# A change to a kernel

A Trainium2 kernel in raw Bass. Each change is traced through the code before it is run; then its result is given, and at the end why.

## The inputs

From the reference program:

~~~python
kernel_name = 'mk_vit_tower_d1_tok_img768_r4_696f25'
~~~

The reference program's inputs, by name, type and shape:

~~~text
x: float32 [2, 3, 64, 64]
L0_tok_W0: float32 [64, 48]
L0_tok_b0: float32 [64]
L0_tok_W1: float32 [64, 192]
L0_tok_b1: float32 [64]
L0_tok_W2: float32 [64, 768]
L0_tok_b2: float32 [64]
L0_tok_Wf: float32 [192, 192]
L0_tok_bf: float32 [192]
L0_tok_idx0: int32 [4096]
L0_tok_idx1: int32 [1024]
L0_tok_idx2: int32 [256]
L0_attn_Wq: float32 [192, 192]
L0_attn_bq: float32 [192]
L0_attn_Wk: float32 [192, 192]
L0_attn_bk: float32 [192]
L0_attn_Wv: float32 [192, 192]
L0_attn_bv: float32 [192]
L0_ffn_router_w: float32 [8, 192]
L0_ffn_w1: float32 [8, 192, 768]
L0_ffn_b1: float32 [8, 768]
L0_ffn_w2: float32 [8, 768, 192]
L0_ffn_b2: float32 [8, 192]
~~~

## The kernel

This version passes the check below. Parts that the changes do not touch are left out, as marked.

~~~python
import numpy as np
import concourse.bass as bass
from concourse import mybir
from contextlib import ExitStack
BATCH, CHANNELS, IMAGE = 2, 3, 64
GROUP = 16
EMBED, LEVELS = 64, 3
MODEL = EMBED * LEVELS
EXPERTS, HIDDEN = 8, 768
SEQ = IMAGE * IMAGE // GROUP
TOKENS = BATCH * SEQ
PATCHES = [4096, 1024, 256]
LEVEL_TOKENS = [n // GROUP for n in PATCHES]
FEATURES = [3, 12, 48]
P = 128
LOW = 256
GATHER_ROWS = 48
B1 = 64
ROWS = B1 + GATHER_ROWS
PICKS = sum(PATCHES)
START = [PATCHES[1] + PATCHES[2], PATCHES[2], 0]
TOKEN_TILES = TOKENS // P
C0, C1 = P, MODEL - P
# ... lines 24 to 28 left out
NH = HIDDEN // 2
EPS = 1e-5
K_LOW = 0
K_HIGH = K_LOW + 2
K_TOKEN = K_HIGH + LEVELS
K_HALF = K_TOKEN + TOKEN_TILES
K_ROW = K_HALF + TOKEN_TILES
K_LOWER = K_ROW + 1
K_SIGN = K_LOWER + 1
K_IDENT = K_SIGN + 2
K_TRI = K_IDENT + P
K_IOTA = K_TRI + P
K_UP1 = K_IOTA + P
K_UP2 = K_UP1 + SEQ
K_END = K_UP2 + SEQ
A_Q, A_K, A_V, A_R = 0, MODEL + 1, 2 * (MODEL + 1), 3 * MODEL + 2
A_END = A_R + EXPERTS
def build(nc, xt, idx, we, fuse, bf, attn, w1, b1, w2, b2, consts, out):
    F, R, I32, U32, U8, BF = (mybir.dt.float32, mybir.dt.float32r, mybir.dt.int32, mybir.dt.uint32,
                              mybir.dt.uint8, mybir.dt.bfloat16)
    ALU, ACT, AX = mybir.AluOpType, mybir.ActivationFunctionType, mybir.AxisListType
    ctx = ExitStack()
    with ctx:
        def sb(name, shape, dt=F):
            return ctx.enter_context(nc.sbuf_tensor(name, shape, dt))
        def sem(name):
            return ctx.enter_context(nc.semaphore(name))
        z2_dram = nc.dram_tensor("z2_dram", (TOKENS, XG), F).ap()
        K = sb("K", [P, K_END])
        ident, tri, iota = K[:, K_IDENT:K_TRI], K[:, K_TRI:K_IOTA], K[:, K_IOTA:K_UP1]
# ... lines 59 to 65 left out
        probs = cut(old_picks, 0, TOKEN_TILES, SEQ)
        probs_t = cut(old_picks, 1024, TOKEN_TILES, 2, P)
        qt0 = cut(old_picks, 2048, TOKENS)
        qt1 = cut(old_picks, 2560, TOKENS)[0:C1 + 1]
        v_sb = cut(old_picks, 3072, TOKEN_TILES, MODEL)
# ... lines 71 to 73 left out
        ebias = fuse_sb[:, LEVELS * MODEL:LEVELS * (MODEL + 1)]
        t12 = sb("t12", [B1, 2, P])
        cat = sb("cat", [P, LEVELS, SEQ])
        bf_sb = sb("bf_sb", [P, MODEL])
# ... lines 78 to 80 left out
        wv0, wv1 = attn0[:, A_V:A_R], attn1[:, A_V:A_R]
        rw0, rw1 = attn0[:, A_R:A_END], attn1[0:C1, A_R:A_END]
        qk0, qk1 = sb("qk0", [C0, MODEL + 1]), sb("qk1", [C1 + 1, MODEL + 1])
        h = sb("h", [P, TOKEN_TILES, MODEL])
        stats = sb("stats", [P, TOKEN_TILES, 6])
        mv = sb("mv", [P, TOKEN_TILES, 2])
        vareps = sb("vareps", [P, TOKEN_TILES])
        rstd = sb("rstd", [P, TOKEN_TILES])
        z = sb("z", [P, TOKEN_TILES, MODEL])
        zt0, zt1 = sb("zt0", [C0, TOKENS]), sb("zt1", [C1 + 1, TOKENS])
        nmax = sb("nmax", [P, TOKEN_TILES])
        esum = sb("esum", [P, TOKEN_TILES])
        rsum = sb("rsum", [P, TOKEN_TILES])
        h2 = sb("h2", [P, TOKEN_TILES, MODEL])
        b2_sb = sb("b2_sb", [EXPERTS, MODEL])
# ... lines 96 to 128 left out
        before = sb("before", [P, TABLE, EXPERTS])
# ... lines 130 to 135 left out
        b1_raw, b1_rows = sb("b1_raw", [P, NH]), sb("b1_rows", [P, NH], R)
# ... lines 137 to 147 left out
        with ExitStack() as raw:
            w1_0_raw = raw.enter_context(nc.sbuf_tensor("w1_0_raw", [C0, EXPERTS * HIDDEN], F))
            w1_1_raw = raw.enter_context(nc.sbuf_tensor("w1_1_raw", [P, EXPERTS * HIDDEN], F))
        w1_0_low = sb("w1_0_low", [C0, EXPERTS * HIDDEN], R)
        w1_1 = sb("w1_1", [P, EXPERTS * HIDDEN], R)
        with ExitStack() as front:
            def fsb(name, shape, dt=F):
                return front.enter_context(nc.sbuf_tensor(name, shape, dt))
            xtab = fsb("xtab", [P, 2 * LEVELS, ROWS])
            xtab_hi = fsb("xtab_hi", [P, 2 * LEVELS, ROWS], R)
            xtab_lo = fsb("xtab_lo", [P, 2 * LEVELS, ROWS], R)
            onehot = fsb("onehot", [P, 2, 2, 512], R)
# ... lines 160 to 166 stand in the diff
        hid = sb("hid", [P, HIDDEN])
        hid_t = sb("hid_t", [P, FK, P])
        bank = [ctx.enter_context(nc.psum_tensor(f"bank{i}", [P, 512], F)) for i in range(8)]
# ... lines 170 to 188 stand in the diff
        payload_ready, table_psum, table_ready = sem("payload_ready"), sem("table_psum"), sem("table_ready")
        comb_ready, comb_psum, comb_sb, init_psum, init_sb = (sem("comb_ready"), sem("comb_psum"), sem("comb_sb"),
                                                              sem("init_psum"), sem("init_sb"))
        w1_high_ready, w1_0_low_ready, w1_1_ready = sem("w1_high_ready"), sem("w1_0_low_ready"), sem("w1_1_ready")
        x_high = sem("x_high")
        b1_cleared, b1_in, b1_ready = sem("b1_cleared"), sem("b1_in"), sem("b1_ready")
        out_stored = sem("out_stored")
        column_ready, scatter_column_ready = sem("column_ready"), sem("scatter_column_ready")
        xt_psum, xt_copied = sem("xt_psum"), sem("xt_copied")
        gather_done = [sem(f"gather_done{i}") for i in range(2)]
        up_psum, gelu_done, ht_psum, ht_act, ht_dve = (sem("up_psum"), sem("gelu_done"), sem("ht_psum"),
                                                       sem("ht_act"), sem("ht_dve"))
# ... lines 201 to 219 stand in the diff
                for dst, rows in ((w1_0_raw[:, at], slice(0, C0)), (w1_1_raw[0:C1, at], slice(C0, MODEL)),
                                  (w1_1_raw[C1:P, at], slice(C0, MODEL))):
                    sp.dma_start(dst.rearrange("p (e f) -> p e f", e=2), w1e[rows, :, :]).then_inc(w1_in, 16)
            for e in range(0, EXPERTS, 2):
                sp.dma_start(w2_sb[:, e * FK * MODEL:(e + 2) * FK * MODEL].rearrange("p (k c) -> p k c", c=MODEL),
                             w2[e:e + 2, :, :].rearrange("e (k p) c -> p (e k) c", p=P)).then_inc(w2_in, 16)
            for t in range(TOKEN_TILES):
                sp.wait_ge(z2_ready, t + 1)
                rows = slice(t * P, (t + 1) * P)
                sp.dma_start(z2_dram[rows, 0:MODEL], z2[:, t, :]).then_inc(z2_stored, 16)
                sp.dma_start(z2_dram[rows, MODEL:XG], z2[:, t, C0:MODEL]).then_inc(z2_stored, 16)
            for b in range(BATCH):
                sp.wait_ge(init_sb, b + 1)
                sp.dma_start(out.rearrange("(t p) c -> p t c", p=P)[:, 2 * b:2 * b + 2, :],
                             out_init[:, 2 * b:2 * b + 2, :]).then_inc(out_stored, 16)
            sp.wait_ge(out_stored, 16 * BATCH)
        @block.gpsimd
        def _(pool):
            for level in (2, 1, 0):
                highs, f = GATHER_ROWS // FEATURES[level], FEATURES[level]
                src = we[level].rearrange("f g e -> f (g e)")
                for b in range(BATCH):
                    dst = we_sb[B1 * b:B1 * b + GATHER_ROWS, level, :, :].rearrange("r g e -> r (g e)")
                    pool.dma_start(dst, src if highs == 1 else src[None, :, :].to_broadcast(
# ... lines 244 to 262 stand in the diff
                nc.gpsimd.indirect_dma_start(
                    out=xg[par][:, :], out_offset=None, in_=z2_dram,
                    in_offset=bass.IndirectOffsetOnAxis(gi_col[par][:, 0:1].bitcast(U32), 0)
                ).then_inc(gather_done[par], 16)
            def scatter_column(j, par):
                nc.gpsimd.tensor_copy(si_col[par][:, :], sidx[:, bass.ds(j, 1)]).then_inc(scatter_column_ready, 1)
            def scatter(par):
                nc.gpsimd.indirect_dma_start(
                    out=out, out_offset=bass.IndirectOffsetOnAxis(si_col[par][:, 0:1].bitcast(U32), 0),
                    in_=ys[par][:, :], in_offset=None, bounds_check=TOKENS - 1, oob_is_err=False,
                    compute_op=ALU.add).then_inc(scatter_done, 16)
# ... lines 274 to 276 left out
            pool.wait_ge(z2_stored, 16 * 2 * TOKEN_TILES)
# ... lines 278 to 287 left out
            pool.wait_ge(out_stored, 16 * BATCH)
# ... lines 289 to 309 left out
            waited()
            pool.wait_ge(gather_done[1], 16 * ((used + 1) // 2))
            waited()
        @block.scalar
        def _(act):
# ... lines 315 to 321 stand in the diff
            act.dma_start(b2_sb[:, :], b2).then_inc(misc_in, 16)
            act.wait_ge(b1_cleared, 1)
            for n in range(2):
                for part in range(2):
                    row = 64 * n + 32 * part
                    act.dma_start(b1_raw[row:row + EXPERTS, :], b1[:, n * NH:(n + 1) * NH]).then_inc(b1_in, 16)
            act.wait_ge(qk_psum, 1)
            nc.scalar.mul(qk0[:, :], bank[6][0:C0, 256:257 + MODEL], float(MODEL) ** -0.5).then_inc(qk_sb, 1)
            nc.scalar.mul(qk1[:, :], bank[7][0:C1 + 1, 256:257 + MODEL], float(MODEL) ** -0.5).then_inc(qk_sb, 1)
            for n, (rows, col, k) in enumerate(((LEVEL_TOKENS[2], EMBED, 1), (LEVEL_TOKENS[1], 0, 0))):
                act.wait_ge(tok_psum, n + 1)
                for b in range(BATCH):
                    nc.scalar.copy(t12[0:rows, k, EMBED * b:EMBED * (b + 1)],
                                   bank[2 + b][0:rows, col:col + EMBED]).then_inc(tok_sb, 1)
            act.wait_ge(wf_in, 16 * 3)
            for level in (2, 1):
                act.wait_ge(cat_psum, 3 - level)
# ... lines 339 to 380 stand in the diff
                for n in range(2):
                    act.wait_ge(up_psum, products + n + 1)
                    last = nc.scalar.activation(hid[:, n * NH:(n + 1) * NH], bank[2 * par + n][:, 0:NH], ACT.Gelu)
                last.then_inc(gelu_done, 1)
            gelu(0, 0)
            act.wait_ge(expert_ready, 1)
            used = act.value_load(tiles_used[0:1, 0:1], min_val=2 * TOKENS // P, max_val=SLOT_TILES)
            with act.Fori(0, (SLOT_TILES + 1) // 2) as i:
                for par in range(2):
                    j = 2 * i + par
                    with act.If(j < used):
                        act.wait_ge(ht_psum, j + 1)
                        nc.scalar.copy(hid_t[:, 0:FK // 2, :], bank[4][:, 0:NH]).then_inc(ht_act, 1)
# ... lines 394 to 397 left out
        def _(dve):
            chain = [0]
            def link(ins):
                chain[0] += 1
                ins.then_inc(dv, 1)
                dve.wait_ge(dv, chain[0])
            nc.vector.memset(ones_b[:, :], 1.0).then_inc(ones_ready, 1)
            nc.vector.memset(zt1[C1:C1 + 1, :], 1.0).then_inc(gp_set, 1)
            nc.vector.memset(b1_raw[:, :], 0.0).then_inc(b1_cleared, 1)
# ... lines 407 to 410 left out
            nc.vector.tensor_tensor(xtab_lo[:, :, :], xtab[:, :, :], xtab_hi[:, :, :].bitcast(F),
                                    ALU.subtract).then_inc(xtab_ready, 1)
            dve.wait_ge(k_in, 16)
            def make_onehot(n):
                level, col, width, piece = pieces[n]
                dve.wait_ge(pick_in[piece], 16)
                if n >= 2:
                    dve.wait_ge(picked_psum, n - 1)
                for k in range(2):
                    nc.vector.tensor_scalar(onehot[:, n % 2, k, 0:width], pick_bytes[:, col:col + width, 0],
                                            K[:, K_LOW + k:K_LOW + k + 1], None,
                                            ALU.is_equal).then_inc(onehot_ready, 1)
            def mask_high(n):
                level, col, width, piece = pieces[n]
                dve.wait_ge(picked_psum, n + 1)
                nc.vector.scalar_tensor_tensor(
                    out=gathered[0:ROWS, col:col + width], in0=pick_bytes[0:ROWS, col:col + width, 1],
                    scalar=K[0:ROWS, K_HIGH + level:K_HIGH + level + 1], in1=bank[n % 2][0:ROWS, 0:width],
                    op0=ALU.is_equal, op1=ALU.mult).then_inc(picked_sb, 1)
            make_onehot(0)
            for n in range(1, len(pieces)):
# ... lines 432 to 463 stand in the diff
                    at = slice(e * HIDDEN, (e + 1) * HIDDEN)
# ... lines 465 to 502 stand in the diff
                last = nc.vector.max(top[:, t, :], logits[:, t, :])
            link(last)
            nc.vector.tensor_tensor(gap[:, :], top[:, :, 1], top[:, :, 0], ALU.subtract).then_inc(gap_ready, 1)
            for t in range(TOKEN_TILES):
                last = nc.vector.max_index(topi[:, t, :], top[:, t, :], logits[:, t, :])
            link(last)
            link(nc.vector.tensor_copy(topf[:, :, :], topi[:, :, 0:2].rearrange("p t c -> p c t")))
            for c in range(2):
                last = nc.vector.tensor_tensor(
                    chosen[:, c, :, :], iota[:, None, 0:EXPERTS].to_broadcast([P, TOKEN_TILES, EXPERTS]),
                    topf[:, c, :, None].to_broadcast([P, TOKEN_TILES, EXPERTS]), ALU.is_equal)
            link(last)
            nc.vector.tensor_tensor(member[:, :, :], chosen[:, 0, :, :], chosen[:, 1, :, :],
                                    ALU.add).then_inc(member_ready, 1)
# ... lines 517 to 524 left out
            nc.vector.tensor_tensor(comb[:, :, :], comb[:, :, :], comb2[:, :, :], ALU.add).then_inc(comb_ready, 1)
# ... lines 526 to 552 left out
            nc.vector.tensor_tensor(in_row[:, :, :], iota[:, None, :].to_broadcast([P, 8, P]),
                                    slot_row[:, :, None].to_broadcast([P, 8, P]), ALU.is_equal).then_inc(payload_ready, 1)
# ... lines 555 to 563 left out
            nc.vector.tensor_scalar(gidx[:, :], token_psum, 1.0, 0.0, ALU.subtract, ALU.max).then_inc(gidx_ready, 1)
# ... lines 565 to 568 left out
            nc.vector.tensor_scalar(sidx[:, :], sidxf[:, :], 1.0, None, ALU.subtract).then_inc(table_ready, 1)
            def copy_rows(j, par):
                nc.vector.tensor_copy(pick_b1[par][:, :], is_expert[:, bass.ds(j, 1)].to_broadcast([P, P]))
                nc.vector.tensor_copy(x0_high[par][:, :], bank[6][:, 0:P])
                nc.vector.tensor_scalar(x1_high[par][:, :], bank[6][:, P:2 * P], K[:, K_SIGN:K_SIGN + 1], None,
                                        ALU.mult).then_inc(x_high, 1)
# ... lines 575 to 577 left out
                nc.vector.scalar_tensor_tensor(
                    out=x1_low[par][:, :], in0=bank[6][:, P:2 * P], scalar=K[:, K_SIGN:K_SIGN + 1],
                    in1=x1_high[par][:, :].bitcast(F), op0=ALU.mult, op1=ALU.subtract).then_inc(xt_copied, 1)
            for b in range(BATCH):
                dve.wait_ge(init_psum, b + 1)
                nc.vector.tensor_tensor(out_init[:, 2 * b:2 * b + 2, :],
                                        bank[2 + b][:, 0:2 * MODEL].rearrange("p (t c) -> p t c", t=2),
                                        h2[:, 2 * b:2 * b + 2, :], ALU.add).then_inc(init_sb, 1)
# ... lines 586 to 590 left out
            with dve.Fori(0, (SLOT_TILES + 1) // 2) as i:
                for par in range(2):
                    j = 2 * i + par
                    with dve.If(j < used):
# ... lines 595 to 601 left out
                        nc.vector.tensor_scalar(ys[par][:, :], bank[7][:, 0:MODEL], slot_w[:, bass.ds(j, 1)], None,
                                                ALU.mult).then_inc(y_ready, 1)
# ... lines 604 to 606 left out
        def _(pe):
            def keep_warm(n, bank_n):
                for _ in range(n):
                    nc.tensor.matmul(bank[bank_n][:, :], ones_b[:, 0:P], ones_b[:, :], start=True, stop=True)
# ... lines 611 to 620 left out
            def pick(n):
                level, col, width, piece = pieces[n]
                if n >= 2:
                    pe.wait_ge(picked_sb, n - 1)
                for k in range(2):
                    pe.wait_ge(onehot_ready, 2 * n + k + 1)
                    for part, tab in enumerate((xtab_hi, xtab_lo)):
                        last = nc.tensor.matmul(bank[n % 2][0:ROWS, 0:width], tab[:, 2 * level + k, :],
# ... lines 629 to 643 stand in the diff
                        r = slice(B1 * b, B1 * b + GATHER_ROWS)
                        c = START[0] + g * SEQ
                        last = nc.tensor.matmul(bank[4 + b][B1 * b:B1 * b + EMBED, 0:SEQ], we_sb[r, 0, g, :],
# ... lines 647 to 747 stand in the diff
            pe.wait_ge(member_ready, 1)
            memb = member[:, :, :].rearrange("p t e -> p (t e)")
            nc.tensor.matmul(bank[4][:, 0:32], tri_b[:, :], memb, start=True, stop=False, skip_group_check=True)
            for t in range(1, TOKEN_TILES):
                nc.tensor.matmul(bank[4][:, EXPERTS * t:32], ones_b[:, 0:P], memb[:, 0:32 - EXPERTS * t],
# ... lines 753 to 759 left out
            for t in range(TOKEN_TILES):
                last = nc.tensor.transpose(bank[1][0:EXPERTS, P * t:P * (t + 1)], comb[:, t, :], ident)
            last.then_inc(comb_psum, 1)
            keep_warm(8, 7)
            pe.wait_ge(payload_ready, 1)
            for c in range(2 * TOKEN_TILES):
                last = nc.tensor.matmul(bank[5][:, 0:3 * TABLE], in_row[:, c, :],
                                        payload[:, c, :, :].rearrange("p v t -> p (v t)"),
                                        start=(c == 0), stop=(c == 2 * TOKEN_TILES - 1))
            last.then_inc(table_psum, 1)
            pe.wait_ge(comb_sb, 1)
            for t in range(TOKEN_TILES):
                last = nc.tensor.matmul(bank[2 + t // 2][:, MODEL * (t % 2):MODEL * (t % 2 + 1)],
                                        comb_t[:, P * t:P * (t + 1)], b2_sb[:, :], start=True, stop=True)
                if t % 2:
                    last.then_inc(init_psum, 1)
            def transpose_rows(par):
                nc.tensor.transpose(bank[6][:, 0:P], xg[par][:, 0:C0], ident)
                nc.tensor.transpose(bank[6][:, P:2 * P], xg[par][:, C0:XG], ident).then_inc(xt_psum, 1)
            def up_biases(par):
                for n in range(2):
                    r = slice(64 * n, 64 * n + 32 + EXPERTS)
                    nc.tensor.matmul(bank[2 * par + n][:, 0:NH], pick_b1[par][r, :], b1_rows[r, :],
                                     start=True, stop=False)
            def up(e, par, n):
                at = bass.ds(e * HIDDEN + n * NH, NH)
# ... lines 786 to 803 left out
            pe.wait_ge(w1_1_ready, EXPERTS)
# ... lines 805 to 807 left out
            pe.wait_ge(b1_ready, 1)
# ... lines 809 to 842 left out
def kernel(**inputs):
# ... lines 844 to 848 left out
    for level, p in enumerate((1, 2, 4)):
# ... lines 850 to 856 left out
    for level in range(LEVELS):
# ... lines 858 to 863 left out
    for col, name in ((A_Q, "q"), (A_K, "k")):
# ... lines 865 to 875 left out
    for level, col in ((1, K_UP1), (2, K_UP2)):
        n = LEVEL_TOKENS[level]
        pos = np.clip((np.arange(SEQ, dtype=np.float32) + 0.5) * (n / SEQ) - 0.5, 0.0, n - 1)
        lo = np.floor(pos).astype(int)
        hi = np.minimum(lo + 1, n - 1)
# ... lines 881 to 885 left out
    for level in range(LEVELS):
# ... lines 887 to 905 left out
~~~

## The check

Each version is built for the chip and then run in the instruction-level simulator with its race detector on. The run must end, and the outputs must be finite and agree with the reference within bounds. A version can fail by a data race, a semaphore race, a deadlock, NaN or inf, wrong values, a read of memory that it has not written, or a refusal by the build. The simulator fills memory that was never written with NaN and refuses most reads of bytes that still belong to an earlier tile.

## Change 1, to the kernel above

~~~diff
--- before.py
+++ after.py
@@ -160,7 +160,7 @@
             gathered = fsb("gathered", [P, PICKS])
             we_sb = fsb("we_sb", [P, LEVELS, GROUP, EMBED])
         w1_0_high = sb("w1_0_high", [C0, EXPERTS * HIDDEN], R)
-        w1_1_high = sb("w1_1_high", [P, 2, HIDDEN], R)
+        w1_1_high = sb("w1_1_high", [P, 3, HIDDEN], R)
         z2 = sb("z2", [P, TOKEN_TILES, MODEL])
         z2t0, z2t1 = sb("z2t0", [C0, TOKENS]), sb("z2t1", [C1, TOKENS])
         in_row = sb("in_row", [P, 2 * TOKEN_TILES, P], R)
@@ -170,19 +170,21 @@
         k_in, kmat_in, x_in, wf_in = sem("k_in"), sem("kmat_in"), sem("x_in"), sem("wf_in")
         we_in = [sem(f"we_in{level}") for level in range(LEVELS)]
         attn_in, misc_in, w1_in, w2_in = sem("attn_in"), sem("misc_in"), sem("w1_in"), sem("w2_in")
-        pick_in = [sem(f"pick_in{i}") for i in range(4)]
+        pick_in = [sem(f"pick_in{i}") for i in range(7)]
         ones_ready, dv, gp_set = sem("ones_ready"), sem("dv"), sem("gp_set")
         xtab_ready, onehot_ready, picked_psum, picked_sb = (sem("xtab_ready"), sem("onehot_ready"),
                                                             sem("picked_psum"), sem("picked_sb"))
         tok_psum, tok_sb, cat_psum, cat_sb = sem("tok_psum"), sem("tok_sb"), sem("cat_psum"), sem("cat_sb")
         qk_psum, qk_sb = sem("qk_psum"), sem("qk_sb")
         h_psum, h_ready, var_ready, rstd_ready = sem("h_psum"), sem("h_ready"), sem("var_ready"), sem("rstd_ready")
-        z_ready, zt_psum, zt_sb = sem("z_ready"), sem("zt_psum"), sem("zt_sb")
-        v_psum, v_ready, q_psum, q_sb = sem("v_psum"), sem("v_ready"), sem("q_psum"), sem("q_sb")
+        z_ready, zt_psum, v_psum, q_psum = sem("z_ready"), sem("zt_psum"), sem("v_psum"), sem("q_psum")
+        l0_cat_sb, zt_sb, q_sb, v_ready, pt_sb, z2t_sb = (
+            [sem(f"{name}{b}") for b in range(BATCH)]
+            for name in ("l0_cat_sb", "zt_sb", "q_sb", "v_ready", "pt_sb", "z2t_sb"))
         score_psum, nmax_ready, probs_ready = sem("score_psum"), sem("nmax_ready"), sem("probs_ready")
-        pt_psum, pt_sb, pv_psum = sem("pt_psum"), sem("pt_sb"), sem("pv_psum")
+        pt_psum, pv_psum = sem("pt_psum"), sem("pv_psum")
         var2_ready, rstd2_ready, z2_ready = sem("var2_ready"), sem("rstd2_ready"), sem("z2_ready")
-        z2_stored, z2t_psum, z2t_sb, logit_psum = sem("z2_stored"), sem("z2t_psum"), sem("z2t_sb"), sem("logit_psum")
+        z2_stored, z2t_psum, logit_psum = sem("z2_stored"), sem("z2t_psum"), sem("logit_psum")
         gap_ready, egap_ready, member_ready, rank_psum = (sem("gap_ready"), sem("egap_ready"),
                                                           sem("member_ready"), sem("rank_psum"))
         gidx_ready, expert_ready = sem("gidx_ready"), sem("expert_ready")
@@ -201,19 +203,26 @@
         y_psum, y_free, ys_free, y_ready, scatter_done, pool_mark = (sem("y_psum"), sem("y_free"), sem("ys_free"), sem("y_ready"),
                                                             sem("scatter_done"), sem("pool_mark"))
         pieces = [(2, START[2], PATCHES[2], 0)]
-        pieces += [(1, START[1] + 512 * i, 512, 1) for i in range(PATCHES[1] // 512)]
-        pieces += [(0, START[0] + 512 * i, 512, 2 + i // 4) for i in range(PATCHES[0] // 512)]
-        piece_span = [(0, START[1]), (START[1], START[0]), (START[0], START[0] + 2048), (START[0] + 2048, PICKS)]
-        def tokens(b, half):
-            return (2 * b + half) * P
+        pieces += [(1, START[1] + 512 * i, 512, 1 + i) for i in range(PATCHES[1] // 512)]
+        pieces += [(0, START[0] + 512 * i, 512, 3 + i // 2) for i in range(PATCHES[0] // 512)]
+        piece_span = [(0, START[1]), (START[1], START[1] + 512), (START[1] + 512, START[0])]
+        piece_span += [(START[0] + 1024 * i, START[0] + 1024 * (i + 1)) for i in range(PATCHES[0] // 1024)]
+        def image(b):
+            return slice(SEQ * b, SEQ * (b + 1))
         block = ctx.enter_context(nc.Block())
         @block.sync
         def _(sp):
             xin = xt.rearrange("p t (b r) -> p t b r", b=2)
             for b in range(BATCH):
                 sp.dma_start(xtab[:, :, B1 * b:B1 * b + GATHER_ROWS], xin[:, :, b, :]).then_inc(x_in, 16)
-            for n, (lo, hi) in enumerate(piece_span):
+            def load_picks(n):
+                lo, hi = piece_span[n]
                 sp.dma_start(picks[:, lo:hi], idx[lo:hi].partition_broadcast(P)).then_inc(pick_in[n], 16)
+            for n in range(4):
+                load_picks(n)
+            sp.dma_start(K[:, K_IDENT:K_END], consts[:, K_IDENT:K_END]).then_inc(kmat_in, 16)
+            for n in range(4, 7):
+                load_picks(n)
             for e in range(0, EXPERTS, 2):
                 w1e = w1[e:e + 2, :, :].rearrange("e c f -> c e f")
                 at = slice(e * HIDDEN, (e + 2) * HIDDEN)
@@ -244,19 +253,23 @@
                         [highs, f, GROUP * EMBED])).then_inc(we_in[level], 16)
             pool.wait_ge(kmat_in, 16)
             nc.gpsimd.tensor_copy(tri_b[:, :], tri).then_inc(gp_set, 1)
-            half = K[:, K_HALF:K_HALF + TOKEN_TILES]
-            pool.wait_ge(var_ready, 1)
-            nc.gpsimd.tensor_tensor(rstd[:, :], vareps[:, :], half, ALU.pow).then_inc(rstd_ready, 1)
+            half = K[:, K_HALF:K_HALF + 2]
+            def inverse_root(b, variance, done):
+                pool.wait_ge(variance, b + 1)
+                nc.gpsimd.tensor_tensor(rstd[:, 2 * b:2 * b + 2], vareps[:, 2 * b:2 * b + 2], half,
+                                        ALU.pow).then_inc(done, 1)
+            for b in range(BATCH):
+                inverse_root(b, var_ready, rstd_ready)
             def split_low(experts):
                 for e in experts:
                     pool.wait_ge(w1_high_ready, e + 1)
                     at = slice(e * HIDDEN, (e + 1) * HIDDEN)
                     nc.gpsimd.tensor_tensor(w1_0_low[:, at], w1_0_raw[:, at], w1_0_high[:, at].bitcast(F),
                                             ALU.subtract).then_inc(w1_0_low_ready, 1)
-            split_low(range(0, 4))
-            pool.wait_ge(var2_ready, 1)
-            nc.gpsimd.tensor_tensor(rstd[:, :], vareps[:, :], half, ALU.pow).then_inc(rstd2_ready, 1)
-            split_low(range(4, EXPERTS))
+            split_low(range(0, 6))
+            for b in range(BATCH):
+                inverse_root(b, var2_ready, rstd2_ready)
+            split_low(range(6, EXPERTS))
             def gather_column(j, par):
                 nc.gpsimd.tensor_copy(gi_col[par][:, :], gidx[:, bass.ds(j, 1)]).then_inc(column_ready, 1)
             def gather(par):
@@ -315,7 +328,6 @@
             act.dma_start(K[:, 0:K_IDENT], consts[:, 0:K_IDENT]).then_inc(k_in, 16)
             act.dma_start(attn0[:, :], attn[0:C0, :]).then_inc(attn_in, 16)
             act.dma_start(attn1[:, :], attn[C0:MODEL + 1, :]).then_inc(attn_in, 16)
-            act.dma_start(K[:, K_IDENT:K_END], consts[:, K_IDENT:K_END]).then_inc(kmat_in, 16)
             for b in range(BATCH):
                 act.dma_start(fuse_sb[B1 * b:B1 * b + EMBED, :], fuse).then_inc(wf_in, 16)
             act.dma_start(bf_sb[:, :], bf.partition_broadcast(P)).then_inc(wf_in, 16)
@@ -339,42 +351,42 @@
                 nc.scalar.activation(cat[:, level, :], bank[5 + level][:, 0:SEQ], ACT.Identity,
                                      bias=ebias[:, level:level + 1]).then_inc(cat_sb, 1)
             act.wait_ge(cat_psum, 3)
-            for b in range(BATCH):
-                r = slice(B1 * b, B1 * b + EMBED)
-                nc.scalar.activation(cat[r, 0, :], bank[4 + b][r, 0:SEQ], ACT.Identity,
-                                     bias=ebias[r, 0:1]).then_inc(cat_sb, 1)
+            nc.scalar.activation(cat[0:EMBED, 0, :], bank[4][0:EMBED, 0:SEQ], ACT.Identity,
+                                 bias=ebias[0:EMBED, 0:1]).then_inc(l0_cat_sb[0], 1)
             def split_high(experts):
                 act.wait_ge(w1_in, 16 * 3 * EXPERTS // 2)
                 for e in experts:
                     at = slice(e * HIDDEN, (e + 1) * HIDDEN)
-                    if e >= 2:
-                        act.wait_ge(w1_1_ready, e - 1)
-                    nc.scalar.copy(w1_1_high[:, e % 2, :], w1_1_raw[:, at])
+                    if e >= 3:
+                        act.wait_ge(w1_1_ready, e - 2)
+                    nc.scalar.copy(w1_1_high[:, e % 3, :], w1_1_raw[:, at])
                     nc.scalar.copy(w1_0_high[:, at], w1_0_raw[:, at]).then_inc(w1_high_ready, 1)
             split_high(range(0, 2))
             act.wait_ge(zt_psum, 1)
-            nc.scalar.copy(zt0[:, 0:SEQ], bank[2][:, 0:SEQ])
-            nc.scalar.copy(zt1[0:C1, 0:SEQ], bank[2][0:C1, SEQ:2 * SEQ]).then_inc(zt_sb, 1)
+            nc.scalar.copy(zt0[:, image(0)], bank[2][:, 0:SEQ])
+            nc.scalar.copy(zt1[0:C1, image(0)], bank[2][0:C1, SEQ:2 * SEQ]).then_inc(zt_sb[0], 1)
             act.wait_ge(q_psum, 1)
-            nc.scalar.copy(qt0[:, :], bank[6][:, :]).then_inc(q_sb, 1)
+            nc.scalar.copy(qt0[:, image(0)], bank[6][:, 0:SEQ])
+            nc.scalar.copy(qt1[:, image(0)], bank[6][0:C1 + 1, SEQ:2 * SEQ]).then_inc(q_sb[0], 1)
             act.wait_ge(v_psum, 1)
-            nc.scalar.copy(v_sb[:, 0:2, :], bank[4][:, 0:2 * MODEL]).then_inc(v_ready, 1)
+            nc.scalar.copy(v_sb[:, 0:2, :], bank[4][:, 0:2 * MODEL]).then_inc(v_ready[0], 1)
             split_high(range(2, 3))
             for t in range(TOKEN_TILES):
                 act.wait_ge(nmax_ready, t // 2 + 1)
                 nc.scalar.activation(probs[:, t, :], bank[t // 2][:, SEQ * (t % 2):SEQ * (t % 2 + 1)], ACT.Exp,
                                      bias=nmax[:, t:t + 1], accum_out=esum[:, t:t + 1]).then_inc(probs_ready, 1)
-            split_high(range(3, 4))
+                if t == 1:
+                    split_high(range(3, 4))
+            split_high(range(4, 5))
             act.wait_ge(pt_psum, 2)
-            nc.scalar.copy(probs_t[:, 2:4, :, :], bank[3][:, :]).then_inc(pt_sb, 1)
-            split_high(range(4, 6))
+            nc.scalar.copy(probs_t[:, 2:4, :, :], bank[3][:, :]).then_inc(pt_sb[1], 1)
+            split_high(range(5, 7))
             act.wait_ge(z2t_psum, 1)
-            nc.scalar.copy(z2t0[:, 0:SEQ], bank[6][:, 0:SEQ])
-            nc.scalar.copy(z2t1[:, 0:SEQ], bank[6][0:C1, SEQ:2 * SEQ]).then_inc(z2t_sb, 1)
-            split_high(range(6, 7))
+            nc.scalar.copy(z2t0[:, image(0)], bank[6][:, 0:SEQ])
+            nc.scalar.copy(z2t1[:, image(0)], bank[6][0:C1, SEQ:2 * SEQ]).then_inc(z2t_sb[0], 1)
+            split_high(range(7, 8))
             act.wait_ge(gap_ready, 1)
             nc.scalar.activation(egap[:, :], gap[:, :], ACT.Exp).then_inc(egap_ready, 1)
-            split_high(range(7, 8))
             act.wait_ge(comb_psum, 1)
             nc.scalar.copy(comb_t[:, :], bank[1][0:EXPERTS, :]).then_inc(comb_sb, 1)
             def gelu(par, products):
@@ -432,32 +444,33 @@
                 make_onehot(n)
                 mask_high(n - 1)
             mask_high(len(pieces) - 1)
-            def layer_norm(src, ready, rstd_done, dst, done):
-                for t in range(TOKEN_TILES):
+            dve.wait_ge(wf_in, 16 * 3)
+            dve.wait_ge(cat_psum, 3)
+            r = slice(B1, B1 + EMBED)
+            nc.vector.tensor_scalar(cat[r, 0, :], bank[5][r, 0:SEQ], ebias[r, 0:1], None,
+                                    ALU.add).then_inc(l0_cat_sb[1], 1)
+            def statistics(src, b, ready):
+                for t in range(2 * b, 2 * b + 2):
                     last = nc.vector.bn_stats(stats[:, t, :], src[:, t, :])
                 link(last)
-                for t in range(TOKEN_TILES):
+                for t in range(2 * b, 2 * b + 2):
                     last = nc.vector.bn_aggr(mv[:, t, :], stats[:, t, :])
                 link(last)
-                nc.vector.tensor_scalar(vareps[:, :], mv[:, :, 1], EPS, None, ALU.add).then_inc(ready, 1)
-                dve.wait_ge(rstd_done, 1)
-                for t in range(TOKEN_TILES):
+                nc.vector.tensor_scalar(vareps[:, 2 * b:2 * b + 2], mv[:, 2 * b:2 * b + 2, 1], EPS, None,
+                                        ALU.add).then_inc(ready, 1)
+            def normalize(src, b, rstd_done, dst, done):
+                dve.wait_ge(rstd_done, b + 1)
+                for t in range(2 * b, 2 * b + 2):
                     nc.vector.tensor_scalar(dst[:, t, :], src[:, t, :], mv[:, t, 0:1], rstd[:, t:t + 1],
                                             ALU.subtract, ALU.mult).then_inc(done, 1)
-            dve.wait_ge(b1_in, 16 * 4)
-            link(nc.vector.tensor_copy(b1_rows[:, :], b1_raw[:, :]))
-            for row in (32, 96):
-                last = nc.vector.tensor_tensor(b1_rows[row:row + 32, :], b1_raw[row:row + 32, :],
-                                               b1_rows[row:row + 32, :].bitcast(F), ALU.subtract)
-            last.then_inc(b1_ready, 1)
-            dve.wait_ge(wf_in, 16 * 3)
             for b in range(BATCH):
                 dve.wait_ge(h_psum, b + 1)
-                last = nc.vector.tensor_tensor(
+                link(nc.vector.tensor_tensor(
                     h[:, 2 * b:2 * b + 2, :], bank[b][:, 0:2 * MODEL].rearrange("p (t c) -> p t c", t=2),
-                    bf_sb[:, None, :].to_broadcast([P, 2, MODEL]), ALU.add)
-            link(last)
-            layer_norm(h, var_ready, rstd_ready, z, z_ready)
+                    bf_sb[:, None, :].to_broadcast([P, 2, MODEL]), ALU.add))
+                statistics(h, b, var_ready)
+            for b in range(BATCH):
+                normalize(h, b, rstd_ready, z, z_ready)
             dve.wait_ge(gp_set, 3)
             def split_narrow(experts):
                 for e in experts:
@@ -465,38 +478,45 @@
                     dve.wait_ge(w1_high_ready, e + 1)
                     nc.vector.scalar_tensor_tensor(
                         out=w1_1[:, at], in0=w1_1_raw[:, at], scalar=K[:, K_LOWER:K_LOWER + 1],
-                        in1=w1_1_high[:, e % 2, :].bitcast(F), op0=ALU.mult, op1=ALU.subtract).then_inc(w1_1_ready, 1)
-            split_narrow(range(0, 1))
+                        in1=w1_1_high[:, e % 3, :].bitcast(F), op0=ALU.mult, op1=ALU.subtract).then_inc(w1_1_ready, 1)
             dve.wait_ge(zt_psum, 2)
-            nc.vector.tensor_copy(zt0[:, SEQ:2 * SEQ], bank[3][:, 0:SEQ])
-            nc.vector.tensor_copy(zt1[0:C1, SEQ:2 * SEQ], bank[3][0:C1, SEQ:2 * SEQ]).then_inc(zt_sb, 1)
+            nc.vector.tensor_copy(zt0[:, image(1)], bank[3][:, 0:SEQ])
+            nc.vector.tensor_copy(zt1[0:C1, image(1)], bank[3][0:C1, SEQ:2 * SEQ]).then_inc(zt_sb[1], 1)
+            split_narrow(range(0, 2))
+            def negative_maximum(b):
+                dve.wait_ge(score_psum, b + 1)
+                nc.vector.tensor_reduce(nmax[:, 2 * b:2 * b + 2], bank[b][:, :].rearrange("p (t k) -> p t k", t=2),
+                                        AX.X, ALU.max, negate=True).then_inc(nmax_ready, 1)
+            negative_maximum(0)
             dve.wait_ge(q_psum, 2)
-            nc.vector.tensor_copy(qt1[:, :], bank[7][0:C1 + 1, :]).then_inc(q_sb, 1)
-            split_narrow(range(1, 2))
+            nc.vector.tensor_copy(qt0[:, image(1)], bank[7][:, 0:SEQ])
+            nc.vector.tensor_copy(qt1[:, image(1)], bank[7][0:C1 + 1, SEQ:2 * SEQ]).then_inc(q_sb[1], 1)
+            split_narrow(range(2, 3))
             dve.wait_ge(v_psum, 2)
-            nc.vector.tensor_copy(v_sb[:, 2:4, :], bank[5][:, 0:2 * MODEL]).then_inc(v_ready, 1)
-            for b in range(BATCH):
-                dve.wait_ge(score_psum, b + 1)
-                nc.vector.tensor_reduce(nmax[:, 2 * b:2 * b + 2],
-                                        bank[b][:, :].rearrange("p (t k) -> p t k", t=2),
-                                        AX.X, ALU.max, negate=True).then_inc(nmax_ready, 1)
-            split_narrow(range(2, 3))
+            nc.vector.tensor_copy(v_sb[:, 2:4, :], bank[5][:, 0:2 * MODEL]).then_inc(v_ready[1], 1)
             dve.wait_ge(pt_psum, 1)
-            nc.vector.tensor_copy(probs_t[:, 0:2, :, :], bank[2][:, :]).then_inc(pt_sb, 1)
-            dve.wait_ge(probs_ready, TOKEN_TILES)
-            link(nc.vector.reciprocal(rsum[:, :], esum[:, :]))
-            for t in range(TOKEN_TILES):
-                dve.wait_ge(pv_psum, t // 2 + 1)
-                last = nc.vector.scalar_tensor_tensor(
-                    out=h2[:, t, :], in0=bank[4 + t // 2][:, MODEL * (t % 2):MODEL * (t % 2 + 1)],
-                    scalar=rsum[:, t:t + 1], in1=h[:, t, :], op0=ALU.mult, op1=ALU.add)
-            link(last)
-            layer_norm(h2, var2_ready, rstd2_ready, z2, z2_ready)
-            split_narrow(range(3, 5))
+            nc.vector.tensor_copy(probs_t[:, 0:2, :, :], bank[2][:, :]).then_inc(pt_sb[0], 1)
+            negative_maximum(1)
+            split_narrow(range(3, 4))
+            for b in range(BATCH):
+                tiles = slice(2 * b, 2 * b + 2)
+                dve.wait_ge(probs_ready, 2 * b + 2)
+                link(nc.vector.reciprocal(rsum[:, tiles], esum[:, tiles]))
+                dve.wait_ge(pv_psum, b + 1)
+                for t in range(2 * b, 2 * b + 2):
+                    last = nc.vector.scalar_tensor_tensor(
+                        out=h2[:, t, :], in0=bank[4 + b][:, MODEL * (t % 2):MODEL * (t % 2 + 1)],
+                        scalar=rsum[:, t:t + 1], in1=h[:, t, :], op0=ALU.mult, op1=ALU.add)
+                link(last)
+                statistics(h2, b, var2_ready)
+                if b == 0:
+                    split_narrow(range(4, 5))
+            for b in range(BATCH):
+                normalize(h2, b, rstd2_ready, z2, z2_ready)
+            split_narrow(range(5, 6))
             dve.wait_ge(z2t_psum, 2)
-            nc.vector.tensor_copy(z2t0[:, SEQ:2 * SEQ], bank[7][:, 0:SEQ])
-            nc.vector.tensor_copy(z2t1[:, SEQ:2 * SEQ], bank[7][0:C1, SEQ:2 * SEQ]).then_inc(z2t_sb, 1)
-            split_narrow(range(5, 6))
+            nc.vector.tensor_copy(z2t0[:, image(1)], bank[7][:, 0:SEQ])
+            nc.vector.tensor_copy(z2t1[:, image(1)], bank[7][0:C1, SEQ:2 * SEQ]).then_inc(z2t_sb[1], 1)
             dve.wait_ge(logit_psum, 1)
             link(nc.vector.tensor_copy(logits[:, :, :], bank[0][:, 0:TOKEN_TILES * EXPERTS]))
             for t in range(TOKEN_TILES):
@@ -629,15 +649,15 @@
                                                 onehot[:, n % 2, k, 0:width],
                                                 start=(k == 0 and part == 0), stop=(k == 1 and part == 1))
                 last.then_inc(picked_psum, 1)
-            def small_level(level, col):
+            def small_level(level, col, groups):
                 nt = LEVEL_TOKENS[level]
-                for g in range(GROUP):
+                for g in groups:
                     for b in range(BATCH):
                         r = slice(B1 * b, B1 * b + GATHER_ROWS)
                         c = START[level] + g * nt
                         last = nc.tensor.matmul(bank[2 + b][0:nt, col:col + EMBED], gathered[r, c:c + nt],
                                                 we_sb[r, level, g, :], start=(g == 0), stop=(g == GROUP - 1))
-                last.then_inc(tok_psum, 1)
+                return last
             def fine_level(groups):
                 for g in groups:
                     for b in range(BATCH):
@@ -647,101 +667,117 @@
                                                 gathered[r, c:c + SEQ], start=(g == 0), stop=(g == GROUP - 1))
                 return last
             pick(0)
-            pick(1)
-            pe.wait_ge(we_in[2], 32)
-            pe.wait_ge(picked_sb, 1)
-            small_level(2, EMBED)
-            pick(2)
-            pick(3)
-            pe.wait_ge(picked_sb, 3)
-            pe.wait_ge(we_in[1], 32)
-            pe.wait_ge(tok_sb, 2)
-            small_level(1, 0)
-            pe.wait_ge(kmat_in, 16)
-            pe.wait_ge(qk_sb, 2)
-            pe.wait_ge(tok_sb, 2)
-            nc.tensor.matmul(bank[7][:, 0:SEQ], t12[0:LEVEL_TOKENS[2], 1, :],
-                             K[0:LEVEL_TOKENS[2], K_UP2:K_UP2 + SEQ], start=True, stop=True).then_inc(cat_psum, 1)
-            pe.wait_ge(tok_sb, 4)
-            nc.tensor.matmul(bank[6][:, 0:SEQ], t12[0:LEVEL_TOKENS[1], 0, :],
-                             K[0:LEVEL_TOKENS[1], K_UP1:K_UP1 + SEQ], start=True, stop=True).then_inc(cat_psum, 1)
-            pe.wait_ge(we_in[0], 32)
-            keep_warm(6, 2)
-            for n in range(4, len(pieces)):
-                pick(n)
-                pe.wait_ge(picked_sb, n)
-                last = fine_level(range(2 * (n - 4), 2 * (n - 3)))
-            pe.wait_ge(picked_sb, len(pieces))
-            fine_level(range(2 * (len(pieces) - 4), GROUP)).then_inc(cat_psum, 1)
+            for n, (level, col, width, piece) in enumerate(pieces):
+                if n + 1 < len(pieces):
+                    pick(n + 1)
+                pe.wait_ge(picked_sb, n + 1)
+                if n in (0, 1, 3):
+                    pe.wait_ge(we_in[level], 32)
+                if level == 2:
+                    small_level(2, EMBED, range(GROUP)).then_inc(tok_psum, 1)
+                elif level == 1:
+                    if n == 1:
+                        pe.wait_ge(tok_sb, 2)
+                    last = small_level(1, 0, range(8 * (n - 1), 8 * n))
+                    if n == 2:
+                        last.then_inc(tok_psum, 1)
+                else:
+                    last = fine_level(range(2 * (n - 3), 2 * (n - 2)))
+                if n == 4:
+                    pe.wait_ge(kmat_in, 16)
+                    pe.wait_ge(qk_sb, 2)
+                    pe.wait_ge(tok_sb, 4)
+                    for level_n, (k, col_k) in ((2, (1, K_UP2)), (1, (0, K_UP1))):
+                        nt = LEVEL_TOKENS[level_n]
+                        nc.tensor.matmul(bank[5 + level_n][:, 0:SEQ], t12[0:nt, k, :], K[0:nt, col_k:col_k + SEQ],
+                                         start=True, stop=True).then_inc(cat_psum, 1)
+            last.then_inc(cat_psum, 1)
             keep_warm(3, 2)
             pe.wait_ge(wf_in, 16 * 3)
-            pe.wait_ge(cat_sb, 4)
-            for b in range(BATCH):
-                r = slice(B1 * b, B1 * b + EMBED)
-                for half in range(2):
-                    for level in range(LEVELS):
+            pe.wait_ge(cat_sb, 2)
+            pe.wait_ge(l0_cat_sb[0], 1)
+            pe.wait_ge(l0_cat_sb[1], 1)
+            for half in range(2):
+                for level in range(LEVELS):
+                    for b in range(BATCH):
+                        r = slice(B1 * b, B1 * b + EMBED)
                         last = nc.tensor.matmul(bank[b][:, MODEL * half:MODEL * (half + 1)],
                                                 cat[r, level, P * half:P * (half + 1)], wf_sb[r, level, :],
                                                 start=(level == 0), stop=(level == LEVELS - 1))
-                last.then_inc(h_psum, 1)
-            def transposes(src, done, bank0, signal):
-                for b in range(BATCH):
-                    for half in range(2):
-                        t = 2 * b + half
-                        pe.wait_ge(done, t + 1)
-                        c = P * half
-                        nc.tensor.transpose(bank[bank0 + b][:, c:c + P], src[:, t, 0:C0], ident)
-                        last = nc.tensor.transpose(bank[bank0 + b][0:C1, SEQ + c:SEQ + c + P], src[:, t, C0:MODEL],
-                                                   ident)
-                    last.then_inc(signal, 1)
+                        if half == 1 and level == LEVELS - 1:
+                            last.then_inc(h_psum, 1)
+            def transposes(b, src, done, bank_n, signal):
+                pe.wait_ge(done, 2 * b + 2)
+                for half in range(2):
+                    t, c = 2 * b + half, P * half
+                    nc.tensor.transpose(bank[bank_n][:, c:c + P], src[:, t, 0:C0], ident)
+                    last = nc.tensor.transpose(bank[bank_n][0:C1, SEQ + c:SEQ + c + P], src[:, t, C0:MODEL], ident)
+                last.then_inc(signal, 1)
+            def queries(b):
+                pe.wait_ge(zt_sb[b], 1)
+                for n, cols in enumerate((slice(0, C0), slice(C0, MODEL + 1))):
+                    o = bank[6 + b][0:cols.stop - cols.start, SEQ * n:SEQ * (n + 1)]
+                    nc.tensor.matmul(o, qk0[:, cols], zt0[:, image(b)], start=True, stop=False)
+                    last = nc.tensor.matmul(o, qk1[:, cols], zt1[:, image(b)], start=False, stop=True)
+                last.then_inc(q_psum, 1)
+            def values_of(b):
+                for half in range(2):
+                    t = 2 * b + half
+                    o = bank[4 + b][:, MODEL * half:MODEL * (half + 1)]
+                    nc.tensor.matmul(o, zt0[:, P * t:P * (t + 1)], wv0[:, :], start=True, stop=False)
+                    last = nc.tensor.matmul(o, zt1[:, P * t:P * (t + 1)], wv1[:, :], start=False, stop=True)
+                last.then_inc(v_psum, 1)
+            def scores(b):
+                pe.wait_ge(q_sb[b], 1)
+                for half in range(2):
+                    t = 2 * b + half
+                    o = bank[b][:, SEQ * half:SEQ * (half + 1)]
+                    nc.tensor.matmul(o, qt0[:, P * t:P * (t + 1)], zt0[:, image(b)], start=True, stop=False)
+                    last = nc.tensor.matmul(o, qt1[:, P * t:P * (t + 1)], zt1[:, image(b)], start=False, stop=True)
+                last.then_inc(score_psum, 1)
+            def probs_transposed(b):
+                for half in range(2):
+                    t = 2 * b + half
+                    pe.wait_ge(probs_ready, t + 1)
+                    for k in range(2):
+                        c = P * (2 * half + k)
+                        last = nc.tensor.transpose(bank[2 + b][:, c:c + P], probs[:, t, P * k:P * (k + 1)], ident)
+                last.then_inc(pt_psum, 1)
+            def attended(b):
+                pe.wait_ge(v_ready[b], 1)
+                pe.wait_ge(pt_sb[b], 1)
+                for half in range(2):
+                    t = 2 * b + half
+                    for k in range(2):
+                        last = nc.tensor.matmul(bank[4 + b][:, MODEL * half:MODEL * (half + 1)],
+                                                probs_t[:, t, k, :], v_sb[:, 2 * b + k, :],
+                                                start=(k == 0), stop=(k == 1))
+                last.then_inc(pv_psum, 1)
             keep_warm(9, 6)
-            transposes(z, z_ready, 2, zt_psum)
-            pe.wait_ge(zt_sb, 2)
-            for n, (bank_n, cols) in enumerate(((6, slice(0, C0)), (7, slice(C0, MODEL + 1)))):
-                m = cols.stop - cols.start
-                nc.tensor.matmul(bank[bank_n][0:m, :], qk0[:, cols], zt0[:, :], start=True, stop=False)
-                nc.tensor.matmul(bank[bank_n][0:m, :], qk1[:, cols], zt1[:, :], start=False,
-                                 stop=True).then_inc(q_psum, 1)
-            for t in range(TOKEN_TILES):
-                o = bank[4 + t // 2][:, MODEL * (t % 2):MODEL * (t % 2 + 1)]
-                nc.tensor.matmul(o, zt0[:, P * t:P * (t + 1)], wv0[:, :], start=True, stop=False)
-                last = nc.tensor.matmul(o, zt1[:, P * t:P * (t + 1)], wv1[:, :], start=False, stop=True)
-                if t % 2:
-                    last.then_inc(v_psum, 1)
-            pe.wait_ge(q_sb, 2)
-            for t in range(TOKEN_TILES):
-                b = t // 2
-                o = bank[b][:, SEQ * (t % 2):SEQ * (t % 2 + 1)]
-                nc.tensor.matmul(o, qt0[:, P * t:P * (t + 1)], zt0[:, SEQ * b:SEQ * (b + 1)], start=True, stop=False)
-                last = nc.tensor.matmul(o, qt1[:, P * t:P * (t + 1)], zt1[:, SEQ * b:SEQ * (b + 1)],
-                                        start=False, stop=True)
-                if t % 2:
-                    last.then_inc(score_psum, 1)
-            keep_warm(6, 6)
-            for t in range(TOKEN_TILES):
-                pe.wait_ge(probs_ready, t + 1)
-                for k in range(2):
-                    c = P * (2 * (t % 2) + k)
-                    last = nc.tensor.transpose(bank[2 + t // 2][:, c:c + P], probs[:, t, P * k:P * (k + 1)], ident)
-                if t % 2:
-                    last.then_inc(pt_psum, 1)
-            pe.wait_ge(v_ready, 2)
-            pe.wait_ge(pt_sb, 2)
-            for t in range(TOKEN_TILES):
-                o = bank[4 + t // 2][:, MODEL * (t % 2):MODEL * (t % 2 + 1)]
-                for k in range(2):
-                    last = nc.tensor.matmul(o, probs_t[:, t, k, :], v_sb[:, 2 * (t // 2) + k, :],
-                                            start=(k == 0), stop=(k == 1))
-                if t % 2:
-                    last.then_inc(pv_psum, 1)
-            keep_warm(10, 2)
-            transposes(z2, z2_ready, 6, z2t_psum)
-            pe.wait_ge(z2t_sb, 2)
-            pe.wait_ge(misc_in, 16)
-            for t in range(TOKEN_TILES):
-                o = bank[0][:, EXPERTS * t:EXPERTS * (t + 1)]
-                nc.tensor.matmul(o, z2t0[:, P * t:P * (t + 1)], rw0[:, :], start=True, stop=False)
-                last = nc.tensor.matmul(o, z2t1[:, P * t:P * (t + 1)], rw1[:, :], start=False, stop=True)
+            transposes(0, z, z_ready, 2, zt_psum)
+            transposes(1, z, z_ready, 3, zt_psum)
+            queries(0)
+            values_of(0)
+            scores(0)
+            queries(1)
+            values_of(1)
+            probs_transposed(0)
+            scores(1)
+            attended(0)
+            probs_transposed(1)
+            attended(1)
+            keep_warm(6, 2)
+            def logits_of(b):
+                pe.wait_ge(z2t_sb[b], 1)
+                for t in range(2 * b, 2 * b + 2):
+                    o = bank[0][:, EXPERTS * t:EXPERTS * (t + 1)]
+                    nc.tensor.matmul(o, z2t0[:, P * t:P * (t + 1)], rw0[:, :], start=True, stop=False)
+                    last = nc.tensor.matmul(o, z2t1[:, P * t:P * (t + 1)], rw1[:, :], start=False, stop=True)
+                return last
+            for b in range(BATCH):
+                transposes(b, z2, z2_ready, 6 + b, z2t_psum)
+            for b in range(BATCH):
+                last = logits_of(b)
             last.then_inc(logit_psum, 1)
             pe.wait_ge(gp_set, 3)
             keep_warm(4, 2)
~~~

### Trace

1. The diff, in order.
 - `w1_1_high` goes from 2 to 3 slots, 6144 to 9216 bytes a partition.
 - `pick_in` goes from 4 to 7. `zt_sb`, `q_sb`, `v_ready`, `pt_sb` and `z2t_sb` become per-image lists, and `l0_cat_sb` is new.
 - `pieces` and `piece_span` are recut; `image(b)` replaces `tokens`. The `kmat_in` DMA moves from ACT to SP.
 - Pool takes the inverse root per image and splits 0–5, then 6–7.
 - ACT: level-0 `cat` for image 0 only, and a new copy order.
 - DVE: level-0 `cat` for image 1, `statistics`/`normalize` per image; the `b1_in`/`b1_rows`/`b1_ready` block goes.
 - PE: one pipelined loop over pieces, then per-image attention; `pe.wait_ge(misc_in, 16)` goes.

2. Space and aliasing. Growth is 3 KiB; several declarations are left out, so no total can be formed. `w1_0_high`, `w1_1_high` and `z2` follow `front`, so they can lie over `gathered` or `we_sb`. Could ACT write them too early? `split_high` follows `act.wait_ge(cat_psum, 3)`. PE raises the third count on the last `fine_level` matmul, after every pick and every `picked_sb`. Closed.

3. Picks. The spans are (0,256), (256,768), (768,1280), then four of 1024 from 1280 to 5376. Pieces 1 and 2 use `pick_in[1]` and `pick_in[2]`; pieces 3..10 use 3,3,4,4,5,5,6,6. Each piece lies inside its span. Closed.

4. PE loop over 11 pieces.
 - n=0: `pick(1)`, `picked_sb` ≥ 1, level 2.
 - n=1: `pick(2)`, `picked_sb` ≥ 2, `tok_sb` ≥ 2, level-1 groups 0–7. n=2: groups 8–15, then `tok_psum` = 2.
 - n=3: fine groups 0–1. n=10: groups 14–15, no further pick.
 - Can `pick(n+1)` block against DVE? DVE runs `make_onehot(n+1)` needing `picked_psum` ≥ n, which `pick(n-1)` supplies. It moves.
 - At n=4, `qk_sb` ≥ 2 and `tok_sb` ≥ 4 precede the writes of banks 7 and 6, whose ACT readers are those counts. `kmat_in` covers `K_UP1` and `K_UP2`. Closed.

5. Level 0 and h. ACT reads bank 4 rows 0–63, DVE reads bank 5 rows 64–127, both after `cat_psum` 3. PE waits for `cat_sb` 2 and both `l0_cat_sb`. The h groups interleave in different banks, and each half finishes before the other opens. `h_psum` becomes 1 on bank 0's last matmul and 2 on bank 1's. `ebias` is covered by `dve.wait_ge(wf_in, 16 * 3)`. Closed.

6. Layer norm. `link` follows `bn_stats` and `bn_aggr`; `vareps` raises `var_ready` to 1, then 2; pool writes the matching two columns. Could the second norm overwrite `vareps` under pool's read? DVE has passed `rstd_ready` ≥ 2 in `normalize(h, 1, ...)` before it. `K_HALF` arrives under `k_in`, which DVE waited for before raising `var_ready`. Closed.

7. Attention waits.
 - ACT makes `zt_sb[0]`, DVE `zt_sb[1]`; `queries(b)` waits on its own. Bank 6 holds image 0 and bank 7 image 1.
 - `scores(0)` needs `q_sb[0]` from ACT, which needs only `q_psum` 1. DVE's `negative_maximum(0)` then gets `score_psum` 1.
 - `probs_transposed(0)` gets `probs_ready` 2, and bank 2's ACT reader is ordered through `zt_sb[0]`. `negative_maximum(1)` follows `pt_sb[0]`; `scores(1)` needs only `q_sb[1]`, raised earlier by DVE.
 - `attended(0)` overwrites bank 4 after `v_ready[0]`; `attended(1)` overwrites bank 5 after `v_ready[1]`.
 - `transposes(b, z2, ...)` reuse banks 6 and 7 after `q_sb`; logits reuse bank 0 after `probs_ready`. No bank conflict here.

8. Three-slot weights. ACT e=3 waits `w1_1_ready` 1, e=4 waits 2, e=6 waits 4, e=7 waits 5. DVE runs splits 0–1, then 2, then 3, then 4 inside the image loop, then 5. Split 4 needs `w1_high_ready` 5, made right after the probabilities. Pool's `split_low(range(0, 6))` needs 6, which ACT reaches after `pt_psum` 2. No cycle in this stretch.

9. The removed b1 block. Who raises `b1_ready` now? The only printed increment was `last.then_inc(b1_ready, 1)`, deleted with the `wait_ge(b1_in, 16 * 4)` and both writes of `b1_rows`. No added line restores it, yet PE still has `pe.wait_ge(b1_ready, 1)` and `up_biases` reads `b1_rows`. Lines left out are unchanged, so they gained no producer. On the printed code PE stops there for ever, ACT's GELUs get no `up_psum`, and the run cannot end.

10. The removed `misc_in` wait. ACT issues `act.dma_start(b2_sb[:, :], b2).then_inc(misc_in, 16)`. The only printed wait on `misc_in` was the deleted line before the logits. The initial-output matmul still reads `b2_sb[:, :]` after `pe.wait_ge(comb_sb, 1)`.
 Does `comb_sb` order the DMA? It is raised by an ACT copy. ACT issued the DMA earlier, but issuing is not completion: the Trainium skill's DMA page says the ordering available is the completion semaphore, once the full increment has arrived. ACT waits on no `misc_in` in printed lines.
 Could another DMA's count help? `wf_in` belongs to earlier DMAs on that queue and `b1_in` to later ones, and the `b1_in` wait is gone. So a DMA write and a PE read of `b2_sb` stand unordered.

11. Which comes first? PE's program order is the logits, `comb_psum`, the table matmuls, the `b2_sb` matmuls, and only later `pe.wait_ge(b1_ready, 1)`. Nothing printed before `comb_sb` needs `b1_rows`: `comb_t` comes from ACT after `comb_psum`, and the routing chain runs on logits. PE therefore reaches the unordered read before it stalls. Lines 753 to 759 are left out; an unseen `misc_in` wait there would remove the race and leave the hang.

12. Forecast. The missing `b1_ready` producer is a certain hang, so a pass is very unlikely. The `b2_sb` read is unordered on every schedule and lies earlier on PE, so a race detector should report it first. A data race is forecast, with deadlock the close second.

Verdict before the run: it fails with a data race (chance of passing: 2 in 100).

### Result

The version failed with a data race.

~~~text
RaceCondition: Single-core race (core 0)
READ(b2_sb) without proper synchronization with prior op WRITE(b2_sb) that updates misc_in to 16, but this READ only waited on misc_in >= 0. The prior op is SDMA packets on HWDGE queue of Activation (qActDynamicHW) engines 0,1,2,3,4,5,6,7 (#6 on engine 0).
Prior Instruction I-295 : ACT DMACopy out=[dt.float32@b2_sb_set:[[192, 8], [1, 192]]] in=[dt.float32@in_b2_set:[[192, 8], [1, 192]]] queue=qActDynamicHW mode=Copy oob_is_err=True cce_op=AluOpType.bypass single_packet=False ant_dge_precooked=True  update:S[misc_in]+=16
Current Instruction I-1174 :  PE Matmult wait:S[comb_sb]>=1 out=[dt.float32@bank2_set:[[512, 128], [1, 192]]] in=[dt.float32@b2_sb_set:[[192, 8], [1, 192]], dt.float32@comb_t_set:[[512, 8], [1, 128]]] start_tensor_calc=True stop_tensor_calc=True tile_size=(32, 128) tile_position=(0, 0) 
~~~

## Trying a fix

Step 10 found this race: the message's `misc_in` to 16 belongs to ACT's `b2_sb` DMA, while `misc_in >= 0` and `comb_sb` ≥ 1 belong to PE's matmul. The change deleted the wait. Step 9's deleted `b1_rows` block hides behind it; both are restored.

~~~diff
--- before.py
+++ after.py
@@ -472,4 +472,10 @@
             for b in range(BATCH):
                 normalize(h, b, rstd_ready, z, z_ready)
+            dve.wait_ge(b1_in, 16 * 4)
+            link(nc.vector.tensor_copy(b1_rows[:, :], b1_raw[:, :]))
+            for row in (32, 96):
+                last = nc.vector.tensor_tensor(b1_rows[row:row + 32, :], b1_raw[row:row + 32, :],
+                                               b1_rows[row:row + 32, :].bitcast(F), ALU.subtract)
+            last.then_inc(b1_ready, 1)
             dve.wait_ge(gp_set, 3)
             def split_narrow(experts):
@@ -805,4 +811,5 @@
             last.then_inc(table_psum, 1)
             pe.wait_ge(comb_sb, 1)
+            pe.wait_ge(misc_in, 16)
             for t in range(TOKEN_TILES):
                 last = nc.tensor.matmul(bank[2 + t // 2][:, MODEL * (t % 2):MODEL * (t % 2 + 1)],
~~~

PE now waits for the full `misc_in` count before reading `b2_sb`, and `b1_ready` again has a producer after both writes of `b1_rows`. The four `b1_in` DMAs need only `b1_cleared`, raised early by DVE, so the moved block adds no cycle; its `link` keeps the chain count. No space is added. The remaining risk is a fault hidden behind the first, likely in SBUF space shared by tiles or in left-out lines. Chance of passing: 85 in 100.

The patched version passed the check.

The pass confirms that the two restorations together are enough; neither hunk was run alone, so the predicted stall at `b1_ready` stays a reading of the printed lines, and the patched version was not run on a chip. The patch cures the race and keeps the per-image rewrite. The `b1_rows` block now stands after `normalize(h, ...)`; its old place before `dve.wait_ge(wf_in, 16 * 3)` would serve too, as would the wait before the logits.

## Why change 1 failed

By the Trainium skill's DMA page, data has landed only once the completion semaphore holds the full increment; an earlier issue is not enough. Before the change, the wait ahead of the logits covered the later bias read as well, since both are in PE's program order. A semaphore wait also needs a producer, which the deleted DVE block was.

On a chip nothing guarantees the order either, though the load is issued so early that stale data is improbable; the stall, by the printed lines, would hang it.

The trace in hindsight. Steps 9 to 11 decided it and hold: step 10 found the race, step 9 the missing producer, and step 11 put the read before the stall in PE's program. One clause of step 4 is loose: only `qk_sb` counts ACT's reads of banks 6 and 7, while `tok_sb` counts its copies from banks 2 and 3 into `t12`; nothing else rests on it. Step 11 left lines 753 to 759 open; the message shows that no wait on `misc_in` stood there. Step 2 formed no space total; the failing version built and ran as far as the reported read, and the patched version passed.

To carry over. When a rewrite deletes a DMA wait, list every later access to the bytes it covered, on that engine or ordered behind it, and see that each still has an order after the completion. When it deletes an instruction that raises a semaphore, list every wait on that semaphore. For a read of what a DMA writes, the DMA's earlier issue, on whichever queue, does not replace its completion count.
